# A change to a kernel

A Trainium2 kernel in raw Bass. Each change is traced through the code before it is run; then its result is given, and at the end why.

## The reference

~~~python
import numpy as np
import jax
import jax.numpy as jnp
def _softmax(x, axis=-1):
    return jax.nn.softmax(x, axis=axis)
def _gelu(x):
    return jax.nn.gelu(x, approximate=True)
def _silu(x):
    return jax.nn.silu(x)
def _sigmoid(x):
    return jax.nn.sigmoid(x)
def _layernorm(x, axis=-1, eps=1e-05):
    m = jnp.mean(x, axis=axis, keepdims=True)
    v = jnp.var(x, axis=axis, keepdims=True)
    return (x - m) / jnp.sqrt(v + eps)
def _scatter_add(tgt, idx, src, axis=0):
    return tgt.at[idx].add(src)
def _segment_sum(src, seg, n):
    return jax.ops.segment_sum(src, seg, n)
kernel_name = 'mk_adaln_d1_jaxref_r4_50fd78'
def setup_inputs(seed: int=0):
    np.random.seed(seed)
    _w = jnp.asarray
    def _L0_attn_setup():
        import jax, jax.numpy as jnp
        import numpy as np
        import math
        B, S, D = (4, 512, 256)
        H = 16
        HD = D // H
        DL = 64
        LAMBDA_DECAY = 0.01
        key = jax.random.key(seed)
        ks = jax.random.split(key, 8)
        sc = lambda fan_in: 1.0 / math.sqrt(fan_in)
        return {'x': jax.random.normal(ks[0], (B, S, D), dtype=jnp.float32), 'W_q': jax.random.normal(ks[1], (D, D), dtype=jnp.float32) * sc(D), 'W_k': jax.random.normal(ks[2], (D, D), dtype=jnp.float32) * sc(D), 'W_v': jax.random.normal(ks[3], (D, D), dtype=jnp.float32) * sc(D), 'W_o': jax.random.normal(ks[4], (D, D), dtype=jnp.float32) * sc(D), 'W_down_kv': jax.random.normal(ks[5], (D, DL), dtype=jnp.float32) * sc(D), 'W_up_k': jax.random.normal(ks[6], (DL, D), dtype=jnp.float32) * sc(DL), 'W_up_v': jax.random.normal(ks[7], (DL, D), dtype=jnp.float32) * sc(DL)}
    _L0_attn_in = _L0_attn_setup()
    def _L0_ffn_setup():
        import jax, jax.numpy as jnp
        import numpy as np
        BLOCK = 16
        _GRID = jnp.array([0.0, 0.5, 1.0, 1.5, 2.0, 3.0, 4.0, 6.0], dtype=jnp.float32)
        _MID = jnp.array([0.25, 0.75, 1.25, 1.75, 2.5, 3.5, 5.0], dtype=jnp.float32)
        def fp4_quant_dequant(x):
            shape = x.shape
            xb = x.reshape(shape[:-1] + (shape[-1] // BLOCK, BLOCK))
            scale = jnp.max(jnp.abs(xb), axis=-1, keepdims=True) / 6.0
            scale = jnp.maximum(scale, jnp.float32(1e-12))
            xn = xb / scale
            idx = jnp.searchsorted(_MID, jnp.abs(xn))
            q = _GRID[idx] * jnp.sign(xn) * scale
            return q.reshape(shape)
        def fp4_linear(x, w):
            xq = fp4_quant_dequant(x)
            wq = fp4_quant_dequant(w)
            return jnp.einsum('bsk,nk->bsn', xq, wq)
        key = jax.random.key(seed)
        k1, k2, k3, k4 = jax.random.split(key, 4)
        H, I = (256, 704)
        x = jax.random.normal(k1, (4, 1024, H), dtype=jnp.float32)
        w_gate = jax.random.normal(k2, (I, H), dtype=jnp.float32) * 0.02
        w_up = jax.random.normal(k3, (I, H), dtype=jnp.float32) * 0.02
        w_down = jax.random.normal(k4, (H, I), dtype=jnp.float32) * 0.02
        return {'x': x, 'w_gate': w_gate, 'w_up': w_up, 'w_down': w_down}
    _L0_ffn_in = _L0_ffn_setup()
    _L0_c = _w((lambda *s: np.random.randn(*s).astype(np.float32) * 0.05)(8, 256))
    _L0_wmod = _w((lambda *s: np.random.randn(*s).astype(np.float32) * 0.05)(256, 6 * 256) * 256 ** (-0.5))
    _d = {'L0_attn_x': _L0_attn_in['x'], 'L0_attn_W_q': _L0_attn_in['W_q'], 'L0_attn_W_k': _L0_attn_in['W_k'], 'L0_attn_W_v': _L0_attn_in['W_v'], 'L0_attn_W_o': _L0_attn_in['W_o'], 'L0_attn_W_down_kv': _L0_attn_in['W_down_kv'], 'L0_attn_W_up_k': _L0_attn_in['W_up_k'], 'L0_attn_W_up_v': _L0_attn_in['W_up_v'], 'L0_ffn_w_gate': _L0_ffn_in['w_gate'], 'L0_ffn_w_up': _L0_ffn_in['w_up'], 'L0_ffn_w_down': _L0_ffn_in['w_down'], 'L0_c': _L0_c, 'L0_wmod': _L0_wmod}
    _x0 = _d['L0_attn_x']
    _d['L0_attn_x'] = jax.random.normal(jax.random.fold_in(jax.random.key(seed), 1), (8, 1024, 256), dtype=_x0.dtype)
    del _x0
    return _d
def reference(L0_attn_x, L0_attn_W_q, L0_attn_W_k, L0_attn_W_v, L0_attn_W_o, L0_attn_W_down_kv, L0_attn_W_up_k, L0_attn_W_up_v, L0_ffn_w_gate, L0_ffn_w_up, L0_ffn_w_down, L0_c, L0_wmod):
    def _L0_attn_ref(x, W_q, W_k, W_v, W_o, W_down_kv, W_up_k, W_up_v):
        import jax, jax.numpy as jnp
        import numpy as np
        import math
        B, S, D = (4, 512, 256)
        H = 16
        HD = D // H
        DL = 64
        LAMBDA_DECAY = 0.01
        b, s, d = x.shape
        q = x @ W_q
        k = x @ W_k
        v = x @ W_v
        latent_kv = (k + v) @ W_down_kv
        k_rec = (latent_kv @ W_up_k).reshape(b, s, H, HD).transpose(0, 2, 1, 3)
        v_rec = (latent_kv @ W_up_v).reshape(b, s, H, HD).transpose(0, 2, 1, 3)
        qh = q.reshape(b, s, H, HD).transpose(0, 2, 1, 3)
        scores = jnp.einsum('bhqd,bhkd->bhqk', qh, k_rec) / math.sqrt(d)
        t = jnp.arange(s, dtype=jnp.float32)
        decay = jnp.exp(-LAMBDA_DECAY * jnp.abs(t[:, None] - t[None, :]))
        scores = scores * decay[None, None, :, :]
        attn = jax.nn.softmax(scores, axis=-1)
        out = jnp.einsum('bhqk,bhkd->bhqd', attn, v_rec)
        out = out.transpose(0, 2, 1, 3).reshape(b, s, d)
        return out @ W_o
    def _L0_ffn_ref(x, w_gate, w_up, w_down):
        import jax, jax.numpy as jnp
        import numpy as np
        BLOCK = 16
        _GRID = jnp.array([0.0, 0.5, 1.0, 1.5, 2.0, 3.0, 4.0, 6.0], dtype=jnp.float32)
        _MID = jnp.array([0.25, 0.75, 1.25, 1.75, 2.5, 3.5, 5.0], dtype=jnp.float32)
        def fp4_quant_dequant(x):
            shape = x.shape
            xb = x.reshape(shape[:-1] + (shape[-1] // BLOCK, BLOCK))
            scale = jnp.max(jnp.abs(xb), axis=-1, keepdims=True) / 6.0
            scale = jnp.maximum(scale, jnp.float32(1e-12))
            xn = xb / scale
            idx = jnp.searchsorted(_MID, jnp.abs(xn))
            q = _GRID[idx] * jnp.sign(xn) * scale
            return q.reshape(shape)
        def fp4_linear(x, w):
            xq = fp4_quant_dequant(x)
            wq = fp4_quant_dequant(w)
            return jnp.einsum('bsk,nk->bsn', xq, wq)
        gate = fp4_linear(x, w_gate)
        y = fp4_linear(x, w_up)
        h = jax.nn.silu(gate) * y
        return fp4_linear(h, w_down)
    x = L0_attn_x
    mod = (_silu(L0_c) @ L0_wmod).reshape(L0_c.shape[0], 6, 1, -1)
    sa, ca, ga, sb, cb, gb = (mod[:, 0], mod[:, 1], mod[:, 2], mod[:, 3], mod[:, 4], mod[:, 5])
    ga = (2 * (ga >= 0) - 1) * jnp.maximum(jnp.abs(ga), 0.25)
    gb = (2 * (gb >= 0) - 1) * jnp.maximum(jnp.abs(gb), 0.25)
    h = _layernorm(x, axis=-1) * (1 + ca) + sa
    x = x + ga * _L0_attn_ref(h, L0_attn_W_q, L0_attn_W_k, L0_attn_W_v, L0_attn_W_o, L0_attn_W_down_kv, L0_attn_W_up_k, L0_attn_W_up_v)
    h = _layernorm(x, axis=-1) * (1 + cb) + sb
    x = x + gb * _L0_ffn_ref(h, L0_ffn_w_gate, L0_ffn_w_up, L0_ffn_w_down)
    return x
_drawn_inputs = setup_inputs
def setup_inputs(seed=0):
    import zlib
    import numpy as np
    out = dict(_drawn_inputs(seed))
    spreads = {}
    factors = {'L0_attn_W_q': 8.0,
     'L0_attn_W_k': 6.599,
     'L0_attn_W_v': 6.954,
     'L0_attn_W_o': 4.923,
     'L0_attn_W_down_kv': 5.309,
     'L0_attn_W_up_k': 8.0,
     'L0_attn_W_up_v': 4.9,
     'L0_ffn_w_gate': 38.056,
     'L0_ffn_w_up': 32.363,
     'L0_ffn_w_down': 32.083,
     'L0_c': 4.258,
     'L0_wmod': 4.318}
    for name, (base, spread) in spreads.items():
        noise = np.random.default_rng([zlib.crc32(name.encode()), seed]).standard_normal(out[name].shape)
        drawn = base * np.exp(spread * noise) if base else spread * noise
        out[name] = jnp.asarray(drawn.astype(out[name].dtype))
    for name, factor in factors.items():
        out[name] = (out[name] * factor).astype(out[name].dtype)
    return out
~~~

## The kernel

This version passes the check below. Parts that the changes do not touch are left out, as marked.

~~~python
from contextlib import ExitStack
import concourse.bass as bass
from concourse import mybir
F32 = mybir.dt.float32
BF16 = mybir.dt.bfloat16
U32 = mybir.dt.uint32
ALU = mybir.AluOpType
ACT = mybir.ActivationFunctionType
AX = mybir.AxisListType
P = 128
B, S, D = 8, 1024, 256
H, HD, DL = 16, 16, 64
# ... lines 13 to 16 left out
TILES = S // P
HALF = 512
UH = 4
UNITS = H // UH
TERMS = 6
KROWS = TERMS * HD
# ... lines 23 to 26 left out
ROWS = KROWS + 3
TOEPLITZ = 2 * S - P
QUANT_STEPS = 10
# ... lines 30 to 37 left out
def setup_stage(nc, ctx, t, keep):
    st = ctx.enter_context(ExitStack())
    def sb(name, shape, dt):
        return st.enter_context(nc.sbuf_tensor(name, shape, dt))
    def sem(name):
        return st.enter_context(nc.semaphore(name))
# ... lines 44 to 57 left out
    block = st.enter_context(nc.Block())
    @block.sync
    def _(sp):
# ... lines 61 to 69 left out
        sp.dma_start(keep["ident"][:], t["ident"]).then_inc(weights_in, 16)
# ... lines 71 to 97 left out
    def _(dve):
# ... lines 99 to 110 left out
        nc.vector.tensor_scalar(keep["wq_s"][:], keep["wq"][:], float(D) ** -0.5, None, ALU.mult).then_inc(setup_done, 1)
        dve.wait_ge(setup_done, 4)
    st.close()
def project_stage(nc, ctx, t, keep):
    st = ctx.enter_context(ExitStack())
    TH = HALF // P
    BLOCKS = 8
    RING = 8
    def sb(name, shape, dt):
        return st.enter_context(nc.sbuf_tensor(name, shape, dt))
    def sem(name):
        return st.enter_context(nc.semaphore(name))
# ... lines 123 to 138 left out
    lat_ps = st.enter_context(nc.psum_tensor("lat_ps", [P, HALF], F32))
    v_ps = st.enter_context(nc.psum_tensor("v_ps", [P, HALF], F32))
# ... lines 141 to 151 left out
    parts_free = [sem(f"parts_free{i}") for i in range(RING)]
    v_free = [sem(f"v_free{i}") for i in range(2)]
    block = st.enter_context(nc.Block())
# ... lines 155 to 158 left out
    def _(sp):
# ... lines 160 to 165 left out
        def store(b, hf):
            for n in range(BLOCKS):
# ... lines 168 to 170 left out
                sp.dma_start(t["splits"][b, 2 * tensor + version, :, chunk * P:(chunk + 1) * P,
                                         hf * HALF:(hf + 1) * HALF].rearrange("t p c -> p t c"),
                             parts[:, n % RING]).then_inc(parts_free[n % RING], 16)
# ... lines 174 to 187 left out
        for i in range(RING):
            sp.wait_ge(parts_free[i], 16 * (1 + BLOCKS // RING * 2))
# ... lines 190 to 194 left out
        for i in range(RING):
            sp.wait_ge(parts_free[i], 16 * (1 + BLOCKS // RING * 2 * B))
# ... lines 197 to 199 left out
    def _(dve):
        dve.sem_inc(x_free, 2)
        dve.sem_inc(q_free, 1)
        dve.sem_inc(k_free, 1)
# ... lines 204 to 216 left out
        def normalise(b, hf):
# ... lines 218 to 224 left out
            dve.sem_inc(x_free, 1)
        def splits(b, hf):
            h = 2 * b + hf
            def scaled(n):
# ... lines 229 to 234 left out
                if n % 4 == 3:
                    dve.wait_ge(full_ready, BLOCKS * h + n + 1)
                    dve.sem_inc((q_free, k_free)[tensor], 1)
            def without_high(n):
                dve.wait_ge(high_ready, BLOCKS * h + n + 1)
                nc.vector.tensor_tensor(rest[:, n % RING, :], full[:, n % RING, :], parts[:, n % RING, 0, :],
# ... lines 241 to 259 left out
    @block.gpsimd
    def _(pool):
# ... lines 262 to 271 left out
        def low_parts(b, hf):
            for n in range(BLOCKS):
# ... lines 274 to 276 left out
                nc.gpsimd.tensor_tensor(parts[:, n % RING, 2, :], rest[:, n % RING, :], parts[:, n % RING, 1, :],
# ... lines 278 to 287 left out
    @block.tensor
    def _(pe):
        def turn(b, hf):
            h = 2 * b + hf
            pe.wait_ge(xhat_ready, TH * (h + 1))
            for i in range(TH):
                for k in range(DC):
                    mm = pe.transpose(xt_ps[:, k, i * P:(i + 1) * P], xhat[hf][:, i, k * P:(k + 1) * P],
                                      keep["ident"][:])
# ... lines 297 to 312 left out
        def project_kv(b, hf):
# ... lines 314 to 319 left out
            for i in range(TH):
                at = (v_ps, lat_ps)[i // 2][:, i % 2 * D:(i % 2 + 1) * D]
                mm = pe.matmul(at, lat_t[hf][:, i * P:(i + 1) * P], keep["wup_v"][:], start=True, stop=True)
                if i % 2 == 1:
                    mm.then_inc(v_ready, 1)
        def steps(b):
            for hf in range(2):
                project_q(b, hf)
                latent(b, hf)
                if later(b, hf, 1):
                    turn(*later(b, hf, 1))
                project_kv(b, hf)
        turn(0, 0)
# ... lines 333 to 335 left out
    @block.scalar
    def _(act):
        for i in range(RING):
            act.sem_inc(parts_free[i], 16)
        for i in range(2):
            act.sem_inc(v_free[i], 16 * UNITS)
        act.sem_inc(lat_free, 1)
        act.wait_ge(v_preset, 5)
        n_mod = DC * B
        def modulate(b, hf):
            h = 2 * b + hf
            count = held(act, h + 1)
            for k in range(DC):
                at = held(act, k * B + b)
# ... lines 350 to 352 left out
                nc.scalar.activation(h_t[hf][:, k, :], xt_ps[:, k, :], ACT.Identity,
                                     bias=keep["mod_cols"][:, bass.ds(at, 1)],
                                     scale=keep["mod_cols"][:, bass.ds(n_mod + at, 1)]).then_inc(h_ready, 1)
        def copy_latent(b, hf):
            h = 2 * b + hf
            act.wait_ge(lat_ready, h + 1)
            nc.scalar.activation(lat_t[hf][:], lat_ps[0:DL, :], ACT.Copy).then_inc(lat_copied, 1)
        def copy_v(b, hf):
            h = 2 * b + hf
            act.wait_ge(v_free[hf], 16 * UNITS * (b + 1))
            for i, bank in enumerate((v_ps, lat_ps)):
                act.wait_ge(v_ready, 2 * h + i + 1)
                nc.scalar.activation(
                    v_out[hf][:, 2 * i:2 * i + 2, :, 0:HD],
                    bank[:].rearrange("p (t h c) -> p t h c", t=2, h=H), ACT.Copy).then_inc(v_copied, 1)
            act.wait_ge(v_copied, 2 * (h + 1))
            act.sem_inc(lat_free, 1)
        def high(b, hf, n):
            h = 2 * b + hf
            act.wait_ge(full_ready, BLOCKS * h + n + 1)
            act.wait_ge(parts_free[n % RING], 16 * (BLOCKS // RING * h + n // RING + 1))
            nc.scalar.activation(parts[:, n % RING, 0, :], full[:, n % RING, :], ACT.Copy).then_inc(high_ready, 1)
        def middle(b, hf, n):
            act.wait_ge(rest_ready, BLOCKS * (2 * b + hf) + n + 1)
            nc.scalar.activation(parts[:, n % RING, 1, :], rest[:, n % RING, :], ACT.Copy).then_inc(middle_ready, 1)
# ... lines 378 to 395 left out
def load_stack(sp, t, dst, terms, b, u, version, loaded):
    for n, part in enumerate(terms):
        sp.dma_start(dst[n * HD:(n + 1) * HD],
                     t["splits"][b, version, part, u * UH * HD:(u + 1) * UH * HD, :].rearrange(
                         "(h d) s -> d h s", d=HD)).then_inc(loaded, 16)
def attend_stage(nc, ctx, t, w):
    st = ctx.enter_context(ExitStack())
    STEPS = 16
    MAX_TILES = UH * TILES
    PER_STEP = MAX_TILES // STEPS
    AHEAD = MAX_TILES // 2
    DIAG = 4
    SCORE_TILES = STEPS * UH
# ... lines 409 to 414 stand in the diff
    def sb(name, shape, dt):
        return st.enter_context(nc.sbuf_tensor(name, shape, dt))
    def sem(name):
        return st.enter_context(nc.semaphore(name))
    low = [[first[0:ROWS]] + [sb(f"{n}_low{i}", [ROWS, UH, S], BF16) for i in range(1, UNITS)]
           for n, first in zip("qk", w["first_low"])]
    up = [[sb(f"{n}_up{i}", [ROWS, UH, S], BF16) for i in range(2)] for n in "qk"]
    v = [sb(f"v{i}", [P, TILES, UH, VW], F32) for i in range(2)]
    probs = sb("probs", [P, PROBS, UH, HALF], F32)
    diag = sb("diag", [P, 2, UH, P], F32)
    shift = sb("shift", [P, 2, UH, HALF], F32)
    toeplitz = w["toeplitz"]
    diag_decay = sb("diag_decay", [P, P], F32)
    unread = sb("unread", [P, 2, S], BF16)
    row_max = sb("row_max", [P, 2, UH * TILES], F32)
    max_rest = sb("max_rest", [P, UH * TILES], F32)
    max_parts = sb("max_parts", [P, 3, UH * TILES], BF16)
    max_turned = sb("max_turned", [3 * UH * TILES, P], BF16)
    max_whole = sb("max_whole", [UH * TILES, P], F32)
    ident_bf = sb("ident_bf", [P, P], BF16)
    out_t = sb("out_t", [P, OUTS, HALF], F32)
# ... lines 436 to 446 stand in the diff
    const_loaded, minus_ones_set, ident_ready = sem("const_loaded"), sem("minus_ones_set"), sem("ident_ready")
    low_loaded = [w["first_low_loaded"]] + [sem(f"low_loaded{i}") for i in range(1, UNITS)]
    up_loaded = [sem(f"up_loaded{i}") for i in range(2)]
    v_loaded = [sem(f"v_loaded{i}") for i in range(2)]
# ... lines 451 to 467 stand in the diff
        return 2 * DIAG * unit + sum(is_diagonal(j) for j in range(g))
    def steps_back(b, u, g, n):
        return (b, u, g - n) if g >= n else (b if u > 0 else b - 1, (u - 1) % UNITS, g - n + STEPS)
    def steps_on(b, u, g):
        return (b, u, g + 1) if g < STEPS - 1 else (b if u < UNITS - 1 else b + 1, (u + 1) % UNITS, 0)
    def tiles_of(b, u, g, last):
        later = 1 if g < STEPS // 2 else 2
        if last and later == 1 or isinstance(b, int) and UNITS * b + u + later >= UNITS * B:
# ... lines 476 to 481 stand in the diff
        def load_low(b, u):
            load_stack(sp, t, low[0][u], Q_TERMS, b, u, Q_LOW, low_loaded[u])
            load_stack(sp, t, low[1][u], K_TERMS, b, u, K_LOW, low_loaded[u])
        def load_up(b, u):
            load_stack(sp, t, up[0][u % 2], Q_TERMS, b, u, Q_UP, up_loaded[u % 2])
            load_stack(sp, t, up[1][u % 2], K_TERMS, b, u, K_UP, up_loaded[u % 2])
        def load_v(b, u):
            sp.dma_start(v[u % 2][:].rearrange("p k h c -> p k (h c)"), t["v"][b, u]).then_inc(v_loaded[u % 2], 16)
        def load_max_rows(unit, u):
            sp.wait_ge(max_turn_copied, 2 * (unit + 1))
            n = UH * TILES
            for q in (low[0][u], up[0][u % 2]):
                for i in range(3):
                    sp.dma_start(q[KROWS + i:KROWS + i + 1].rearrange("o h (c q) -> o (h c) q", q=P),
                                 max_turned[i * n:(i + 1) * n, :]).then_inc(max_rows_loaded, 16)
            if unit > 0:
                sp.wait_ge(shift_loaded[1], 16 * unit)
            sp.dma_start(t["max_whole"], max_whole[:]).then_inc(max_stored, 16)
        def load_shift(unit, hf):
            sp.wait_ge(max_stored, 16 * (unit + 1))
            if unit > 0:
                sp.wait_ge(diag_shifted, 2 * DIAG * (unit - 1) + DIAG * (hf + 1))
            sp.dma_start(shift[:, hf], t["max_whole"].rearrange("(h c) q -> h (c q)", c=TILES)[
                :, hf * HALF:(hf + 1) * HALF].unsqueeze(0).broadcast_to([P, UH, HALF])).then_inc(shift_loaded[hf], 16)
        def store_out(unit, hf):
            b, u, n = unit // UNITS, unit % UNITS, 2 * unit + hf
            queries = slice(hf * HALF, (hf + 1) * HALF)
            sp.wait_ge(out_copied, n + 1)
            for h in range(UH):
                sp.dma_start(t["attn_t"][b, u * UH + h, :, queries],
                             out_t[h * VW:h * VW + HD, n % OUTS, :]).then_inc(out_stored[n % OUTS], 16)
            sp.dma_start(t["sums"][b, u * UH:(u + 1) * UH, queries],
                         out_t[HD:P:VW, n % OUTS, :]).then_inc(out_stored[n % OUTS], 16)
# ... lines 515 to 522 stand in the diff
                if unit > 0:
                    sp.wait_ge(pv_done, STEPS * unit)
                load_v((unit + 1) // UNITS, (unit + 1) % UNITS)
            if unit > 0:
                store_out(unit - 1, 1)
            store_out(unit, 0)
# ... lines 529 to 540 left out
        for at, source in enumerate((2, 5, 3, 4)):
            sp.dma_start(w["wmod_hi"][:, :, at, :], t["wmod"][:, source * D:(source + 1) * D].rearrange(
# ... lines 543 to 550 left out
        for unit in range(UNITS * B):
# ... lines 552 to 555 left out
    @block.gpsimd
    def _(pool):
        for i in range(UNITS):
            nc.gpsimd.memset(low[1][i][KROWS:KROWS + 3], -1.0).then_inc(minus_ones_set, 1)
        for i in range(2):
            nc.gpsimd.memset(up[1][i][KROWS:KROWS + 3], -1.0).then_inc(minus_ones_set, 1)
        pool.wait_ge(const_loaded, 16)
# ... lines 563 to 576 stand in the diff
            nc.gpsimd.tensor_tensor(diag[:, g % 2], diag[:, g % 2], shift[:, hf, :, at:at + P],
                                    ALU.subtract).then_inc(diag_shifted, 1)
        def unit_steps(unit):
            for g in range(DIAG):
                if unit < LATE:
                    decay_diagonal(unit, g)
                shift_diagonal(unit, g)
            for g in range(TILES + DIAG, STEPS):
                if unit < LATE:
                    decay_diagonal(unit, g)
                shift_diagonal(unit, g)
        for unit in range(UNITS * B):
            unit_steps(unit)
# ... lines 590 to 595 stand in the diff
                if i == 0:
                    pe.wait_ge(low_loaded[u], 16 * 2 * TERMS * (b + 1))
                bank_was_free(pe, maxima_done, unit, MAX_TILES, i)
            h, qb = i // TILES, i % TILES
            mm = pe.matmul(max_ps[:, i % 2, half * HALF:(half + 1) * HALF], low[0][u][0:KROWS, h, qb * P:(qb + 1) * P],
                           low[1][u][0:KROWS, h, half * HALF:(half + 1) * HALF], start=True, stop=True)
            if half == 1:
# ... lines 603 to 641 stand in the diff
            if g == 0:
                pe.wait_ge(v_loaded[u % 2], 16 * (unit // 2 + 1))
            if kb == 0:
# ... lines 645 to 651 stand in the diff
            mm.then_inc(pv_done, 1)
        def unit_steps(b, u, first, last):
            unit = UNITS * b + u
            for g in range(STEPS):
                ahead = tiles_of(b, u, g, last)
                for h, halves in enumerate(((0,), (1, 2), (3,), ())):
                    scores(b, u, g, h)
                    if ahead:
                        for j in halves:
# ... lines 661 to 667 stand in the diff
        def max_tiles(u, n):
            for i in range(n):
                for half in range(2):
                    max_tile(0, u, i, half)
        max_tiles(0, MAX_TILES)
        pe.wait_ge(minus_ones_set, UNITS + 2)
# ... lines 674 to 683 left out
        for g in range(STEPS - LAG, STEPS):
            values(B - 1, UNITS - 1, g)
    @block.scalar
    def _(act):
        def copy_out(unit, hf):
            n = 2 * unit + hf
            act.wait_ge(pv_done, TILES * (n + 1))
            if n >= OUTS:
# ... lines 692 to 712 stand in the diff
            unit = UNITS * b + u
            last = unit == UNITS * B - 1
            for g in range(STEPS):
                if not (first and g < PROBS):
# ... lines 717 to 730 stand in the diff
        for b in range(1, B):
            for u in range(UNITS):
                unit_steps(b, u, False)
        diagonal_exp(B - 1, UNITS - 1, STEPS - 1)
        copy_out(UNITS * B - 1, 1)
    @block.vector
    def _(dve):
        nc.vector.tensor_copy(ident_bf[:], w["ident"][:]).then_inc(ident_ready, 1)
        dve.wait_ge(const_loaded, 16)
        def maxima(b, u, i):
            at = S - P - i % TILES * P
# ... lines 742 to 744 left out
            nc.vector.tensor_tensor_reduce(unread[:, i % 2, :], max_ps[:, i % 2, :], toeplitz[:, at:at + S],
                                           1.0, -3.0e38, ALU.mult, ALU.max,
                                           row_max[:, u % 2, i:i + 1]).then_inc(maxima_done, 1)
        def split_maxima(b, u, part):
            unit, whole = UNITS * b + u, row_max[:, u % 2]
            if part == 0:
                dve.wait_ge(maxima_done, MAX_TILES * (unit + 1))
                nc.vector.tensor_copy(max_parts[:, 0, :], whole).then_inc(max_parts_ready, 1)
            elif part == 1:
                dve.wait_ge(max_parts_ready, 3 * unit + 1)
                nc.vector.tensor_tensor(max_rest[:], whole, max_parts[:, 0, :],
                                        ALU.subtract).then_inc(max_rest_ready, 1)
                nc.vector.tensor_tensor(max_parts[:, 1, :], whole, max_parts[:, 0, :],
                                        ALU.subtract).then_inc(max_parts_ready, 1)
            else:
                dve.wait_ge(max_rest_ready, unit + 1)
# ... lines 761 to 779 stand in the diff
        FREE_STEPS = STEPS + STEPS // 2
        def round_weights(step):
            pieces = len(weights) * QUANT_STEPS
# ... lines 783 to 790 stand in the diff
                              weight_scale).then_inc(weight_step, 1)
        def unit_steps(b, u, last):
            unit = UNITS * b + u
            following = (b, u + 1) if u < UNITS - 1 else (b + 1, 0)
            for g in range(STEPS):
                ahead = tiles_of(b, u, g, last)
                for i in range(PER_STEP):
                    if ahead:
# ... lines 799 to 806 stand in the diff
                    round_weights(STEPS * (u - UNITS) + g + FREE_STEPS)
        for i in range(MAX_TILES):
# ... lines 809 to 815 stand in the diff
            unit_steps(0, u, False)
        for b in range(1, B - 1):
            for u in range(UNITS):
                unit_steps(b, u, False)
        for u in range(UNITS):
            unit_steps(B - 1, u, u == UNITS - 1)
# ... lines 822 to 826 left out
def by_block(v):
    return v.unsqueeze(2).broadcast_to([P, v.shape[-1], FP4_BLOCK])
def quantise_step(nc, step, x, buf, scale_part):
# ... lines 830 to 835 left out
    if step == 1:
        return nc.vector.tensor_scalar(scale, amax, 1.0 / 6.0, 1e-12, ALU.mult, ALU.max)
    if step == 2:
        return nc.vector.reciprocal(inverse, scale)
    if step == 3:
        return nc.vector.tensor_scalar(lowered, inverse, 1.0 - 2.0 ** -24, None, ALU.mult)
    if step == 4:
        return nc.vector.tensor_tensor(in_blocks(unit_x), in_blocks(x), by_block(lowered), ALU.mult)
    if step == 5:
        return nc.vector.tensor_scalar(magic.bitcast(U32), unit_x.bitcast(U32), 0x7F800000, None, ALU.bitwise_and)
    if step == 6:
        return nc.vector.tensor_scalar(magic, magic, 1.0, 1.5 * 2.0 ** 22, ALU.max, ALU.mult)
# ... lines 848 to 851 left out
    return nc.vector.tensor_tensor(in_blocks(x), in_blocks(unit_x), by_block(scale), ALU.mult)
def scale_step(nc, step, x, unit_x, scale_part, floor):
# ... lines 854 to 857 left out
    if step == 1:
        return nc.vector.scalar_tensor_tensor(scale, amax, 1.0 / 6.0, floor[:, 0:n], ALU.mult, ALU.max)
    if step == 2:
        return nc.vector.reciprocal(inverse, scale)
    return nc.vector.scalar_tensor_tensor(in_blocks(unit_x), in_blocks(x), 1.0 - 2.0 ** -24, by_block(inverse),
                                          ALU.mult, ALU.mult)
def feed_setup_stage(nc, ctx, t, w):
    st = ctx.enter_context(ExitStack())
    def sb(name, shape, dt):
        return st.enter_context(nc.sbuf_tensor(name, shape, dt))
    def sem(name):
        return st.enter_context(nc.semaphore(name))
# ... lines 870 to 879 left out
    row_ps = st.enter_context(nc.psum_tensor("row_ps", [P, 2, 2, HALF], F32))
    mod_ps = st.enter_context(nc.psum_tensor("wmod_ps", [P, 2, HALF], F32))
    turn_ps = st.enter_context(nc.psum_tensor("wturn_ps", [P, 2, HALF], F32))
# ... lines 883 to 887 left out
    block = st.enter_context(nc.Block())
    MOD_STEPS, SCALINGS = 6, 3
    GU_GROUPS = [(k, j) for k in range(DC) for j in range(0, GC, 4)]
    @block.sync
# ... lines 892 to 897 left out
    @block.gpsimd
    def _(pool):
        nc.gpsimd.tensor_copy(select[:], w["ident"][0:B, 0:B].unsqueeze(2).broadcast_to([B, B, P])
                              ).then_inc(select_ready, 1)
    @block.tensor
    def _(pe):
# ... lines 904 to 910 left out
        for i in range(IC):
# ... lines 912 to 914 left out
            for k in range(DC):
                mm = pe.transpose(turn_ps[0:r, n % 2, k * P:(k + 1) * P], wdn[:, k, i * P:i * P + r], w["ident"][:])
            mm.then_inc(w_turned, 1)
            n += 1
        for k, j0 in GU_GROUPS:
            pe.wait_ge(w_copied, n - 1)
            for j in range(j0, min(j0 + 4, GC)):
                mm = pe.transpose(turn_ps[:, n % 2, (j - j0) * P:(j - j0 + 1) * P], wgu[:, j, k * P:(k + 1) * P],
                                  w["ident"][:])
# ... lines 924 to 937 left out
    @block.scalar
    def _(act):
        def copy_rows(b):
            act.wait_ge(rows_ready, b + 1)
            nc.scalar.activation(w["rows"][:, b].rearrange("p a n -> p (a n)"), row_ps[:, b % 2, 1, :],
                                 ACT.Copy).then_inc(rows_copied, 1)
        n = 0
        for i in range(IC):
            r = P if i < IC - 1 else LAST_I
            act.wait_ge(w_turned, n + 1)
            nc.scalar.activation(wd_t[0:r, i, :], turn_ps[0:r, n % 2, 0:D], ACT.Copy).then_inc(w_copied, 1)
            n += 1
        for k, j0 in GU_GROUPS:
            j1 = min(j0 + 4, GC)
            act.wait_ge(w_turned, n + 1)
            nc.scalar.activation(w["wgu_t"][:, k, j0 * P:j1 * P], turn_ps[:, n % 2, 0:(j1 - j0) * P],
                                 ACT.Copy).then_inc(w_copied, 1)
# ... lines 955 to 957 left out
    @block.vector
    def _(dve):
        dve.wait_ge(mod_ready, 1)
        gates = mod_ps[0:B, 0, :].rearrange("p (a n) -> p a n", a=2)
        nc.vector.tensor_scalar(sign[:], gates, 0.0, 2.0, ALU.is_ge, ALU.mult).then_inc(mod_step, 1)
# ... lines 963 to 965 left out
        nc.vector.tensor_scalar(mod[:, 3, :], mod_ps[0:B, 1, D:2 * D], -1.0, -1.0, ALU.mult, ALU.add).then_inc(mod_step, 1)
        dve.wait_ge(mod_step, 4)
        nc.vector.tensor_tensor(size[:], gates, sign[:], ALU.mult).then_inc(mod_step, 1)
        dve.wait_ge(mod_step, 5)
        nc.vector.scalar_tensor_tensor(mod[:, 0:2, :], size[:], 0.25, sign[:], ALU.max, ALU.mult).then_inc(mod_step, 1)
# ... lines 971 to 975 left out
        for b in range(B):
            dve.wait_ge(rows_ready, b + 1)
            ga, gb = row_ps[:, b % 2, 0, 0:D], row_ps[:, b % 2, 0, D:2 * D]
            nc.vector.tensor_tensor(w["wo_g"][:, b], wo[:], ga.unsqueeze(1).broadcast_to([P, DC, D]),
                                    ALU.mult).then_inc(gated, 1)
            nc.vector.tensor_tensor(w["wd_g"][:, b, 0:full], wd_t[:, 0:full, :],
                                    gb.unsqueeze(1).broadcast_to([P, full, D]), ALU.mult).then_inc(gated, 1)
            nc.vector.tensor_tensor(w["wd_g"][0:LAST_I, b, full], wd_t[0:LAST_I, full, :], gb[0:LAST_I],
                                    ALU.mult).then_inc(gated, 1)
        dve.wait_ge(gated, SCALINGS * B)
    st.close()
def feed_stage(nc, ctx, t, w):
    st = ctx.enter_context(ExitStack())
# ... lines 989 to 999 left out
    def sb(name, shape, dt):
        return st.enter_context(nc.sbuf_tensor(name, shape, dt))
    def sem(name):
        return st.enter_context(nc.semaphore(name))
# ... lines 1004 to 1049 left out
    block = st.enter_context(nc.Block())
# ... lines 1051 to 1062 left out
    def _(sp):
        def load(b, i):
# ... lines 1065 to 1072 left out
            for k in range(DC):
                sp.dma_start(inverse_in[i % 4][:, k, :], t["inverse"][b, k * heads:(k + 1) * heads, tokens].unsqueeze(
                    1).broadcast_to([heads, HD, P])).then_inc(tile_loaded[i % 4], 16)
# ... lines 1076 to 1137 left out
    def _(act):
        for i in range(2):
            act.sem_inc(y_free[i], 16)
        def copy_turned(b, i):
            act.wait_ge(h2_turned, TILES * b + i + 1)
            nc.scalar.activation(turned[i % 2][:].rearrange("p k n -> p (k n)"), turn_ps[:, 0:DC * P],
                                 ACT.Copy).then_inc(turned_copied, 1)
# ... lines 1145 to 1151 left out
        def normalise(b, i):
# ... lines 1153 to 1157 left out
            nc.scalar.activation(normed[:], centred[:], ACT.Copy, scale=rstd[:]).then_inc(normed_ready, 1)
# ... lines 1159 to 1178 left out
        def copy_hidden(b, i):
# ... lines 1180 to 1182 left out
            nc.scalar.activation(hid_t[i % 2][:, 0:full, :].rearrange("p c n -> p (c n)"),
                                 hid_ps[:, 0:full * P], ACT.Copy).then_inc(hid_copied, 1)
            nc.scalar.activation(hid_t[i % 2][0:LAST_I, full, :], hid_ps[0:LAST_I, full * P:(full + 1) * P],
                                 ACT.Copy).then_inc(hid_copied, 1)
# ... lines 1187 to 1210 left out
    def _(pool):
# ... lines 1212 to 1217 left out
        def normalise_attention(b, i):
# ... lines 1219 to 1223 left out
            nc.gpsimd.tensor_tensor(attn[i % 2][:], attn_in[i % 4][:], inverse_in[i % 4][:],
                                    ALU.mult).then_inc(attn_ready, 1)
# ... lines 1226 to 1228 left out
        def modulate(b, i):
# ... lines 1230 to 1235 left out
            nc.gpsimd.tensor_tensor(scaled[:], normed[:], w["rows"][:, b, 1, :], ALU.mult).then_inc(scaled_ready, 1)
# ... lines 1237 to 1239 left out
        def input_product(b, i):
            n = TILES * b + i
            pool.wait_ge(h2_step, H2_STEPS * (n + 1))
            nc.gpsimd.tensor_tensor(in_blocks(h2[i % 4][:]), in_blocks(h2_buf[i % 2][0][:]),
                                    by_block(h2_scale[i % 2][:, 1, :]), ALU.mult).then_inc(h2_done, 1)
        def hidden_product(b, i):
# ... lines 1246 to 1250 left out
            nc.gpsimd.tensor_tensor(in_blocks(hid[i % 2][:]), in_blocks(unit_x[:]),
                                    by_block(hid_scale[i % 2][:, 1, :]), ALU.mult).then_inc(hid_done, 1)
# ... lines 1253 to 1265 left out
    def _(dve):
        dve.sem_inc(down_free, 1)
# ... lines 1268 to 1304 left out
        def hidden(b, i):
# ... lines 1306 to 1309 left out
            nc.vector.tensor_tensor(hid[i % 2][:], gu_ps[:, FF:GU], silu[:], ALU.mult).then_inc(hid_ready, 1)
# ... lines 1311 to 1353 left out
def block_kernel(nc, x, wq, wk, wv, wo, w_down_kv, w_up_k, w_up_v, w_gate, w_up, w_down, c, wmod,
                 ident, decay_rows, toeplitz, diag_decay, out, stages="spaf"):
# ... lines 1356 to 1364 left out
    t["max_whole"] = nc.dram_tensor("max_whole_dram", (UH * TILES, P), F32, kind="Internal").ap()
    with ExitStack() as ctx:
        def sb(stack, name, shape, dt=F32):
            return stack.enter_context(nc.sbuf_tensor(name, shape, dt))
        w = {"ident": sb(ctx, "ident_sb", [P, P]), "silu_c": sb(ctx, "silu_c", [P, DC, B]),
             "wgu": sb(ctx, "wgu", [P, GC, D]), "wdn": sb(ctx, "wdn", [P, DC, FF]),
             "wmod_hi": sb(ctx, "wmod_hi", [P, DC, 4, D])}
# ... lines 1372 to 1423 left out
~~~

## The check

Each version is built for the chip and then run in the instruction-level simulator with its race detector on. The run must end, and the outputs must be finite and agree with the reference within bounds. A version can fail by a data race, a semaphore race, a deadlock, NaN or inf, wrong values, a read of memory that it has not written, or a refusal by the build. The simulator fills memory that was never written with NaN and refuses most reads of bytes that still belong to an earlier tile.

## Change 1, to the kernel above

~~~diff
--- before.py
+++ after.py
@@ -409,6 +409,7 @@
     LAG = 2
     PROBS = 4
     DIAG_EXP = 1
+    RING = 3
     LATE = UNITS * B - 2
     OUTS = 4
     OUT_STORES = UH + 1
@@ -436,11 +437,8 @@
     weight_buf = [first[:].rearrange("p h s -> p (h s)").bitcast(F32) for first in w["first_low"]]
     weight_scale = weight_buf[0][:, GU:GU + 4 * (GU // FP4_BLOCK)].rearrange("p (a n) -> p a n", a=4)
     max_ps = st.enter_context(nc.psum_tensor("max_ps", [P, 2, S], F32))
-    score_ps = st.enter_context(nc.psum_tensor("score_ps", [P, 2, HALF], F32))
-    side_ps = st.enter_context(nc.psum_tensor("side_ps", [P, UH, P], F32))
+    score_ps = st.enter_context(nc.psum_tensor("score_ps", [P, RING, HALF], F32))
     pv_ps = st.enter_context(nc.psum_tensor("pv_ps", [P, HALF], F32))
-    turned_max = side_ps[0:3 * UH * TILES, 0, 0:P // 2].bitcast(BF16)
-    turned_whole = side_ps[0:UH * TILES, 1, :]
     weights_loaded, weight_step = sem("weights_loaded"), sem("weight_step")
     wmod_loaded = sem("wmod_loaded")
     max_stored, shift_loaded = sem("max_stored"), [sem(f"shift_loaded{i}") for i in range(2)]
@@ -451,17 +449,31 @@
     max_rows_loaded = sem("max_rows_loaded")
     max_scores_ready, max_parts_ready, max_rest_ready = (
         sem("max_scores_ready"), sem("max_parts_ready"), sem("max_rest_ready"))
-    max_turn_ready, max_turn_copied = sem("max_turn_ready"), sem("max_turn_copied")
-    scores_ready, pv_done = sem("scores_ready"), sem("pv_done")
-    diag_ready, diag_copied, diag_decayed, diag_shifted, diag_exp_done = (
-        sem("diag_ready"), sem("diag_copied"), sem("diag_decayed"), sem("diag_shifted"), sem("diag_exp_done"))
+    max_turn_copied = sem("max_turn_copied")
+    ring_ready, ring_drained, pv_done = sem("ring_ready"), sem("ring_drained"), sem("pv_done")
+    diag_decayed, diag_shifted, diag_exp_done = sem("diag_decayed"), sem("diag_shifted"), sem("diag_exp_done")
     out_copied = sem("out_copied")
     out_stored = [sem(f"out_stored{i}") for i in range(OUTS)]
-    maxima_done, exp_done = sem("maxima_done"), sem("exp_done")
+    maxima_done = sem("maxima_done")
     block = st.enter_context(nc.Block())
+    def ring_order_table():
+        return {tile: i for i, tile in enumerate(ring_order())}
     def bank_was_free(eng, done, unit, per_unit, i):
         if not (isinstance(unit, int) and per_unit * unit + i < 2):
             eng.wait_ge(done, per_unit * unit + i - 1)
+    def ring_order():
+        yield "turn", 0
+        yield "diagonal", 0, 0
+        for unit in range(UNITS * B):
+            for g in range(STEPS):
+                for h in range(UH):
+                    yield "score", unit, g, h
+                    if h == 1 and g < STEPS - 1 and is_diagonal(g + 1):
+                        yield "diagonal", unit, g + 1
+                    if h == 1 and g == STEPS - 1 and unit < UNITS * B - 1:
+                        yield "diagonal", unit + 1, 0
+                if g == 9 and unit < UNITS * B - 1:
+                    yield "turn", unit + 1
     def is_diagonal(g):
         return g % TILES // DIAG == g // TILES
     def diagonals_before(unit, g):
@@ -476,6 +488,7 @@
             return None
         first = (g * PER_STEP + AHEAD) % MAX_TILES
         return (b, u + later, first) if u + later < UNITS else (b + 1, (u + later) % UNITS, first)
+    ring_at = ring_order_table()
     @block.sync
     def _(sp):
         sp.dma_start(diag_decay[:], t["diag_decay"]).then_inc(const_loaded, 16)
@@ -515,8 +528,7 @@
         def step(unit):
             nonlast = unit < UNITS * B - 1
             if unit > 0:
-                sp.wait_ge(exp_done, SCORE_TILES * unit)
-                sp.wait_ge(diag_copied, 2 * DIAG * unit)
+                sp.wait_ge(ring_drained, ring_at["score", unit, 0, 0])
                 load_shift(unit, 1)
             if nonlast:
                 load_up((unit + 1) // UNITS, (unit + 1) % UNITS)
@@ -563,14 +575,14 @@
         pool.wait_ge(minus_ones_set, UNITS + 2)
         def decay_diagonal(unit, g):
             n = diagonals_before(unit, g)
-            pool.wait_ge(diag_copied, n + 1)
+            pool.wait_ge(ring_drained, ring_at["diagonal", unit, g] + 1)
             if n > 0:
                 pool.wait_ge(diag_shifted, n)
             nc.gpsimd.tensor_tensor(diag[:, g % 2], diag[:, g % 2], diag_decay[:].unsqueeze(1).broadcast_to([P, UH, P]),
                                     ALU.mult).then_inc(diag_decayed, 1)
         def shift_diagonal(unit, g):
             n, hf, at = diagonals_before(unit, g), g // TILES, g % DIAG * P
-            pool.wait_ge(diag_copied if unit >= LATE else diag_decayed, n + 1)
+            pool.wait_ge(diag_decayed, n + 1)
             if n > 0:
                 pool.wait_ge(diag_shifted, n)
             pool.wait_ge(shift_loaded[hf], 16 * (unit + 1))
@@ -590,6 +602,11 @@
     @block.tensor
     def _(pe):
         pe.wait_ge(ident_ready, 1)
+        def ring_free(*tile):
+            at = ring_at[tile]
+            if at >= RING:
+                pe.wait_ge(ring_drained, at - RING + 1)
+            return at % RING
         def max_tile(b, u, i, half):
             unit = UNITS * b + u
             if half == 0:
@@ -603,39 +620,37 @@
                 mm.then_inc(max_scores_ready, 1)
         def turn_maxima(unit):
             pe.wait_ge(max_parts_ready, 3 * (unit + 1))
-            if unit > 0:
-                pe.wait_ge(diag_copied, 2 * DIAG * unit - DIAG)
-            pe.transpose(turned_max, max_parts[:].rearrange("p t n -> p (t n)"), ident_bf[:])
-            pe.transpose(turned_whole, row_max[:, unit % 2], w["ident"][:]).then_inc(max_turn_ready, 1)
+            bank = score_ps[:, ring_free("turn", unit), :]
+            pe.transpose(bank[0:3 * UH * TILES, 0:P // 2].bitcast(BF16),
+                         max_parts[:].rearrange("p t n -> p (t n)"), ident_bf[:])
+            pe.transpose(bank[0:UH * TILES, P:2 * P], row_max[:, unit % 2], w["ident"][:]).then_inc(ring_ready, 1)
         def scores(b, u, g, h):
             hf, kb = g // TILES, g % TILES
-            unit, i = UNITS * b + u, UH * g + h
+            unit = UNITS * b + u
             if g == 0 and h == 0:
                 pe.wait_ge(up_loaded[u % 2], 16 * 2 * TERMS * (2 * b + u // 2 + 1))
                 pe.wait_ge(max_rows_loaded, 16 * 6 * (unit + 1))
             q0, q1 = hf * HALF, (hf + 1) * HALF
             turn = max(q0, min(kb * P, q1))
             ks = slice(kb * P, (kb + 1) * P)
-            bank_was_free(pe, exp_done, unit, SCORE_TILES, i)
+            slot = ring_free("score", unit, g, h)
             if turn > q0:
-                mm = pe.matmul(score_ps[:, i % 2, 0:turn - q0], up[1][u % 2][:, h, ks],
+                mm = pe.matmul(score_ps[:, slot, 0:turn - q0], up[1][u % 2][:, h, ks],
                                up[0][u % 2][:, h, q0:turn], start=True, stop=True)
             if is_diagonal(g):
                 turn += P
             if q1 > turn:
-                mm = pe.matmul(score_ps[:, i % 2, turn - q0:HALF], low[1][u][:, h, ks],
+                mm = pe.matmul(score_ps[:, slot, turn - q0:HALF], low[1][u][:, h, ks],
                                low[0][u][:, h, turn:q1], start=True, stop=True)
-            mm.then_inc(scores_ready, 1)
+            mm.then_inc(ring_ready, 1)
         def diagonals(b, u, g):
             unit, kb = UNITS * b + u, g % TILES
             ks = slice(kb * P, (kb + 1) * P)
-            if g == 0 and unit == 0 or g == TILES + DIAG and unit < UNITS * B - 1:
-                pe.wait_ge(max_turn_copied, 2 * (unit + 1 + (g > 0)))
-            pe.wait_ge(diag_copied, diagonals_before(unit, g))
+            slot = ring_free("diagonal", unit, g)
             for h in range(UH):
-                mm = pe.matmul(side_ps[:, h, :], low[1][u][0:KROWS, h, ks], low[0][u][0:KROWS, h, ks],
+                mm = pe.matmul(score_ps[:, slot, h * P:(h + 1) * P], low[1][u][0:KROWS, h, ks], low[0][u][0:KROWS, h, ks],
                                start=True, stop=True)
-            mm.then_inc(diag_ready, 1)
+            mm.then_inc(ring_ready, 1)
         def values(b, u, g):
             hf, kb = g // TILES, g % TILES
             unit = UNITS * b + u
@@ -645,7 +660,7 @@
                 pe.wait_ge(out_copied, 2 * unit + hf)
             if is_diagonal(g):
                 pe.wait_ge(diag_exp_done, diagonals_before(unit, g + 1))
-            pe.wait_ge(exp_done, SCORE_TILES * unit + UH * (g + 1))
+            pe.wait_ge(ring_drained, ring_at["score", unit, g, UH - 1] + 1)
             for h in range(UH):
                 mm = pe.matmul(pv_ps[h * VW:(h + 1) * VW, :], v[u % 2][:, kb, h, :], probs[:, g % PROBS, h, :],
                                start=(kb == 0), stop=(kb == TILES - 1))
@@ -661,7 +676,8 @@
                             max_tile(ahead[0], ahead[1], ahead[2] + j // 2, j % 2)
                     if h == 1 and is_diagonal((g + 1) % STEPS) and not (last and g == STEPS - 1):
                         diagonals(*steps_on(b, u, g))
-                if not (first and g < LAG):
+                if g % 2 == 1 and not (first and g < LAG):
+                    values(*steps_back(b, u, g, LAG + 1))
                     values(*steps_back(b, u, g, LAG))
                 if g == 9 and not last:
                     turn_maxima(unit + 1)
@@ -692,21 +708,34 @@
                 act.wait_ge(out_stored[n % OUTS], 16 * OUT_STORES * (n // OUTS))
             nc.scalar.activation(out_t[:, n % OUTS, :], pv_ps[:], ACT.Copy).then_inc(out_copied, 1)
         def exp(unit, g, h):
-            i = UH * g + h
+            at = ring_at["score", unit, g, h]
             first = P if is_diagonal(g) and g % DIAG == 0 else 0
             end = HALF - P if is_diagonal(g) and g % DIAG == DIAG - 1 else HALF
-            act.wait_ge(scores_ready, SCORE_TILES * unit + i + 1)
-            nc.scalar.activation(probs[:, g % PROBS, h, first:end], score_ps[:, i % 2, first:end],
-                                 ACT.Exp).then_inc(exp_done, 1)
+            act.wait_ge(ring_ready, at + 1)
+            nc.scalar.activation(probs[:, g % PROBS, h, first:end], score_ps[:, at % RING, first:end],
+                                 ACT.Exp).then_inc(ring_drained, 1)
         def copy_diagonal(b, u, g):
-            n = diagonals_before(UNITS * b + u, g)
-            act.wait_ge(diag_ready, n + 1)
+            n, at = diagonals_before(UNITS * b + u, g), ring_at["diagonal", UNITS * b + u, g]
+            act.wait_ge(ring_ready, at + 1)
             if n >= 2:
                 act.wait_ge(diag_exp_done, n - 1)
-            nc.scalar.activation(diag[:, g % 2], side_ps[:], ACT.Copy).then_inc(diag_copied, 1)
+            nc.scalar.activation(diag[:, g % 2].rearrange("p h n -> p (h n)"), score_ps[:, at % RING, :],
+                                 ACT.Copy).then_inc(ring_drained, 1)
+        def copy_turned(unit):
+            at = ring_at["turn", unit]
+            bank = score_ps[:, at % RING, :]
+            act.wait_ge(ring_ready, at + 1)
+            if unit > 0:
+                act.wait_ge(max_rows_loaded, 16 * 6 * unit)
+                act.wait_ge(max_stored, 16 * unit)
+            nc.scalar.activation(max_turned[:], bank[0:3 * UH * TILES, 0:P // 2].bitcast(BF16),
+                                 ACT.Copy).then_inc(max_turn_copied, 1)
+            nc.scalar.activation(max_whole[:], bank[0:UH * TILES, P:2 * P], ACT.Copy).then_inc(max_turn_copied, 1)
+            act.wait_ge(max_turn_copied, 2 * (unit + 1))
+            act.sem_inc(ring_drained, 1)
         def diagonal_exp(b, u, g):
             unit, at = UNITS * b + u, g % DIAG * P
-            act.wait_ge(exp_done, SCORE_TILES * unit + UH * (g + 1))
+            act.wait_ge(ring_drained, ring_at["score", unit, g, UH - 1] + 1)
             act.wait_ge(diag_shifted, diagonals_before(unit, g + 1))
             nc.scalar.activation(probs[:, g % PROBS, :, at:at + P], diag[:, g % 2], ACT.Exp).then_inc(diag_exp_done, 1)
         def unit_steps(b, u, first):
@@ -717,14 +746,17 @@
                     act.wait_ge(pv_done, STEPS * unit + g - PROBS + 1)
                 for h in range(UH):
                     exp(unit, g, h)
+                    if h == 0 and g == 2 and not first:
+                        copy_out(unit - 1, 1)
+                    if h == 0 and g == TILES + 2:
+                        copy_out(unit, 0)
+                    if h == 1 and is_diagonal((g + 1) % STEPS) and not (last and g == STEPS - 1):
+                        copy_diagonal(*steps_on(b, u, g))
                     if h == DIAG_EXP and not (first and g == 0) and is_diagonal((g - 1) % STEPS):
                         diagonal_exp(*steps_back(b, u, g, 1))
-                if is_diagonal((g + 1) % STEPS) and unit + (g == STEPS - 1) < LATE:
-                    copy_diagonal(*steps_on(b, u, g))
-                if g == 1 and not first:
-                    copy_out(unit - 1, 1)
-                if g == TILES + 1:
-                    copy_out(unit, 0)
+                if g == 9 and not last:
+                    copy_turned(unit + 1)
+        copy_turned(0)
         copy_diagonal(0, 0, 0)
         for u in range(UNITS):
             unit_steps(0, u, u == 0)
@@ -761,19 +793,10 @@
                 dve.wait_ge(max_parts_ready, 3 * unit + 2)
                 nc.vector.tensor_tensor(max_parts[:, 2, :], max_rest[:], max_parts[:, 1, :],
                                         ALU.subtract).then_inc(max_parts_ready, 1)
-        def copy_turned(unit):
-            dve.wait_ge(max_turn_ready, unit + 1)
-            dve.wait_ge(max_rows_loaded, 16 * 6 * unit)
-            if unit > 0:
-                dve.wait_ge(max_stored, 16 * unit)
-            nc.vector.tensor_copy(max_turned[:], turned_max).then_inc(max_turn_copied, 1)
-            nc.vector.tensor_copy(max_whole[:], turned_whole).then_inc(max_turn_copied, 1)
         def decay_diagonal(b, u, g):
-            n = diagonals_before(UNITS * b + u, g)
-            dve.wait_ge(diag_ready, n + 1)
-            dve.wait_ge(diag_exp_done, n - 1)
-            nc.vector.tensor_tensor(diag[:, g % 2], side_ps[:], diag_decay[:].unsqueeze(1).broadcast_to([P, UH, P]),
-                                    ALU.mult).then_inc(diag_copied, 1)
+            dve.wait_ge(ring_drained, ring_at["diagonal", UNITS * b + u, g] + 1)
+            nc.vector.tensor_tensor(diag[:, g % 2], diag[:, g % 2], diag_decay[:].unsqueeze(1).broadcast_to([P, UH, P]),
+                                    ALU.mult).then_inc(diag_decayed, 1)
         gu = w["wgu"][:].rearrange("p k n -> p (k n)")
         weights = (w["wdn"][:].rearrange("p k n -> p (k n)"), gu[:, 0:GU], gu[:, GU:2 * GU])
         SPLIT_AT = ((7, 1), (8, 0), (8, 1))
@@ -783,8 +806,7 @@
             for n in range(pieces * step // FREE_STEPS, pieces * (step + 1) // FREE_STEPS):
                 if n == 0:
                     dve.wait_ge(weights_loaded, 16 * 5)
-                    dve.wait_ge(exp_done, SCORE_TILES * (UNITS * (B - 1) + 1))
-                    dve.wait_ge(diag_copied, 2 * DIAG * (UNITS * (B - 1) + 1))
+                    dve.wait_ge(ring_drained, ring_at["score", UNITS * (B - 1) + 1, 0, 0])
                 else:
                     dve.wait_ge(weight_step, n)
                 quantise_step(nc, n % QUANT_STEPS, weights[n // QUANT_STEPS], weight_buf,
@@ -799,8 +821,6 @@
                         maxima(ahead[0], ahead[1], ahead[2] + i)
                     if not last and (g, i) in SPLIT_AT:
                         split_maxima(*following, SPLIT_AT.index((g, i)))
-                    if not last and (g, i) == (10, 0):
-                        copy_turned(unit + 1)
                 if is_diagonal((g + 1) % STEPS) and LATE <= unit + (g == STEPS - 1) < UNITS * B:
                     decay_diagonal(*steps_on(b, u, g))
                 if not ahead:
@@ -809,7 +829,6 @@
             maxima(0, 0, i)
         for i in range(3):
             split_maxima(0, 0, i)
-        copy_turned(0)
         for i in range(AHEAD):
             maxima(0, 1, i)
         for u in range(UNITS):
~~~

### Trace

1. Hunks in order.
- Constants: `RING = 3` is added in `attend_stage`.
- PSUM: `score_ps` grows from 2 to 3 banks; `side_ps` (1 bank) and its two views go.
- Semaphores: `max_turn_ready`, `scores_ready`, `diag_ready`, `diag_copied` and `exp_done` go; `ring_ready` and `ring_drained` come.
- `ring_order`, `ring_order_table` and `ring_at` number every score, diagonal and turn tile.
- sync: `step` waits on `ring_drained`.
- gpsimd: `decay_diagonal` waits on `ring_drained`; `shift_diagonal` always waits on `diag_decayed`.
- tensor: `ring_free`; turns, scores and diagonals all write `score_ps[:, slot]`; `values` is called in pairs at odd `g`.
- scalar: `exp`, `copy_diagonal` and a new `copy_turned` drain the ring. `copy_diagonal` moves to `h == 1`; the `copy_out` calls move one step later.
- vector: `copy_turned` goes; `decay_diagonal` works in place on `diag` and increments `diag_decayed`; `round_weights` waits on `ring_drained`.

2. PSUM space. `max_ps` is 2 x 1024 x 4 = 8 KiB, four banks; `score_ps` is three banks; `pv_ps` is one. The total is eight, as before (4 + 2 + 1 + 1). Each ring slot is 512 fp32, one bank. Four diagonal blocks of 128 columns fill a slot. A turn uses fp32 columns 0 to 63 (as BF16) and 128 to 255. It fits.

3. Operands. ScalarE may read PSUM in any dtype at element alignment by the Trainium skill's PSUM page, so the bf16 read in `copy_turned` is legal; both destinations are SBUF. `diag` is in SBUF, so the in-place `tensor_tensor` operations have legal operands on GpSimd and VectorE.

4. Does the tensor queue issue tiles in `ring_order`? For unit 0 the table gives turn = 0, diagonal(0,0) = 1, score(0,0) = 2, score(0,1) = 3, diagonal(0,1) = 4, score(0,2) = 5, score(0,3) = 6, score(1,0) = 7, score(1,1) = 8, diagonal(0,2) = 9. In `unit_steps`, `scores(b, u, g, h)` comes first, and `diagonals(*steps_on(b, u, g))` follows at `h == 1`; the turn follows `values` at `g == 9`. At `g == 15`, `(g + 1) % STEPS` is 0, a diagonal, matching `"diagonal", unit + 1, 0`. The loop agrees with the table. The prelude in lines 674 to 683 is left out.

5. The paired `values`. At g = 1 of a later unit the calls are steps 14 and 15 of the previous unit; at g = 3 they are 0 and 1; at g = 15 they are 12 and 13; the printed tail does 14 and 15. Every step appears once, in order. Can `probs` block? `exp` at g = 6 needs `pv_done` for step 2, issued at the end of tensor step 5, and that step needs only drains up to about score(5,0). Step 5's exps need step 1, issued at tensor step 3. No cycle comes from this pairing. `copy_out(unit, 0)` at g = 10 needs step 7, issued at tensor step 9, ahead of score(10,0), so that also closes.

6. Scalar order against the ring. At `h == 1` the scalar code runs `exp(unit, g, 1)`, then `copy_diagonal` of step g+1, then `exp` for h = 2. This matches the table, so `ring_drained` counts in table order. `copy_turned` waits on `max_turn_copied` for both copies before its `act.sem_inc`, so that increment does not run ahead of its own reads.

7. The waits inside the moved `copy_diagonal`. It has
`if n >= 2: act.wait_ge(diag_exp_done, n - 1)`,
since `diag[:, g % 2]` has two slots and diagonal n overwrites diagonal n-2. Where does the exponential of n-2 sit relative to the new call site? The `h` body now reads, in order:
`if h == 1 and is_diagonal((g + 1) % STEPS) ...: copy_diagonal(*steps_on(b, u, g))`
`if h == DIAG_EXP and ... is_diagonal((g - 1) % STEPS): diagonal_exp(*steps_back(b, u, g, 1))`.
`DIAG_EXP` is 1, so both fire in the same iteration with the copy first.

8. First trips by hand, unit 0, `first` true.
- Prelude: `copy_turned(0)`, then `copy_diagonal(0, 0, 0)` with n = 0, no `diag_exp_done` wait.
- g = 0, h = 1: `copy_diagonal(0, 0, 1)`, n = 1, no such wait. `diagonal_exp` is skipped by `not (first and g == 0)`.
- g = 1, h = 0 and h = 1: `exp` of ring tiles 7 and 8. Then `copy_diagonal(0, 0, 2)`: `diagonals_before(0, 2)` = 1 + 1 = 2, so n = 2 and the wait is `diag_exp_done >= 1`.
- `diag_exp_done` is still 0. Its only printed increment is on the activation in `diagonal_exp`, and the first such call, `diagonal_exp(0, 0, 0)`, is the next statement on the same scalar stream, behind this wait.

9. Could anything else raise `diag_exp_done`? No printed line on another engine does. A preset would defeat `values`, which waits for `diagonals_before(unit, g + 1)`, 1 for step 0, to mean that one exponential has finished. Could ScalarE pass the wait? The Trainium skill's PSUM page gives ScalarE a strict FIFO queue, and a wait in the scalar stream precedes the later activation. So the scalar stream waits on itself. In the old code the copy stood after the `h` loop, behind `diagonal_exp` of the step before, which is what made `n - 1` reachable.

10. Consequence. `ring_drained` stops at 9 (tiles 0 to 8). Tensor can issue through ring index 11, then its `ring_free` for index 12 asks for 10. Gpsimd waits for diagonal(0,2) at 10, and later values never finish. Nothing frees the scalar stream. The pattern recurs on every later run: diagonal (30,0), n = 240, would wait for count 239, the exponential of (29,14), also placed after it.

11. Remaining place: `diag_decayed` now has two incrementers. At the LATE boundary the vector engine may increment for diagonal 240 before gpsimd's decay of 239 completes, and `shift_diagonal(29, 15)` waits for 240. The copy's wait covers only exponential 238, so a mixed count looks possible there. It lies at units 29 and 30, which execution does not reach.

12. Ranking. The self-wait at unit 0, g = 1 is certain on every schedule and comes before the late `diag_decayed` ambiguity. The forecast is a deadlock, with the scalar stream held at `copy_diagonal(0, 0, 2)`.

Verdict before the run: it deadlocks (chance of passing: 3 in 100).

### Result

The version produced NaN or inf.

~~~text
NonfiniteError: dt.float32@score_ps_set+512:[[1536, 128], [1, 512]]_acted has 7343 nonfinite elements, 11.20452880859375%
~~~

## Trying a fix

The message names 512 columns from offset 512, row step 1536: all of slot 1 in the three-bank `score_ps`. Before the trace's self-wait, `exp(0, 1, 0)` drains ring tile 7 there. `turn += P` leaves columns 128 to 255 unwritten by `scores`, yet `exp` reads all 512. Those columns hold raw, unshifted `diagonals(0, 0, 1)`, tile 4, whose exponentials overflow; 7343 fits in their 16384 elements. Sharing `score_ps` in `diagonals` set this off: formerly the hole held shifted scores. `exp` must skip every hole; writing fillers would need extra matmuls. Trace steps 8 and 11 found two later faults: `diagonal_exp` must precede `copy_diagonal`, and the vector engine's late decay must wait for earlier `diag_decayed` increments. Both are mended too.

~~~diff
--- before.py
+++ after.py
@@ -709,10 +709,12 @@
             nc.scalar.activation(out_t[:, n % OUTS, :], pv_ps[:], ACT.Copy).then_inc(out_copied, 1)
         def exp(unit, g, h):
-            at = ring_at["score", unit, g, h]
-            first = P if is_diagonal(g) and g % DIAG == 0 else 0
-            end = HALF - P if is_diagonal(g) and g % DIAG == DIAG - 1 else HALF
+            at, hole = ring_at["score", unit, g, h], g % DIAG * P
+            pieces = ((0, hole), (hole + P, HALF)) if is_diagonal(g) else ((0, HALF),)
             act.wait_ge(ring_ready, at + 1)
-            nc.scalar.activation(probs[:, g % PROBS, h, first:end], score_ps[:, at % RING, first:end],
-                                 ACT.Exp).then_inc(ring_drained, 1)
+            for first, end in pieces:
+                if first < end:
+                    drained = nc.scalar.activation(probs[:, g % PROBS, h, first:end],
+                                                   score_ps[:, at % RING, first:end], ACT.Exp)
+            drained.then_inc(ring_drained, 1)
         def copy_diagonal(b, u, g):
             n, at = diagonals_before(UNITS * b + u, g), ring_at["diagonal", UNITS * b + u, g]
@@ -751,8 +753,8 @@
                     if h == 0 and g == TILES + 2:
                         copy_out(unit, 0)
+                    if h == DIAG_EXP and not (first and g == 0) and is_diagonal((g - 1) % STEPS):
+                        diagonal_exp(*steps_back(b, u, g, 1))
                     if h == 1 and is_diagonal((g + 1) % STEPS) and not (last and g == STEPS - 1):
                         copy_diagonal(*steps_on(b, u, g))
-                    if h == DIAG_EXP and not (first and g == 0) and is_diagonal((g - 1) % STEPS):
-                        diagonal_exp(*steps_back(b, u, g, 1))
                 if g == 9 and not last:
                     copy_turned(unit + 1)
@@ -796,4 +798,5 @@
         def decay_diagonal(b, u, g):
             dve.wait_ge(ring_drained, ring_at["diagonal", UNITS * b + u, g] + 1)
+            dve.wait_ge(diag_decayed, diagonals_before(UNITS * b + u, g))
             nc.vector.tensor_tensor(diag[:, g % 2], diag[:, g % 2], diag_decay[:].unsqueeze(1).broadcast_to([P, UH, P]),
                                     ALU.mult).then_inc(diag_decayed, 1)
~~~

Every column that `exp` reads is now written by its own tile, and `diagonal_exp` fills the hole in `probs` before `values` reads it. The exponential of diagonal n - 2 precedes the copy that waits for it, and ring order is unchanged. At n = 240 the vector engine waits for 240 earlier decays. The new risk is that the first of two pieces carries no increment, so one count relies on in-order scalar completion. The left-out tensor prelude remains unseen. Chance of passing: 80 in 100.

The patched version passed the check.

The run confirms that the three hunks together let the version end with finite, agreeing outputs; it was not run on a chip. The patch cures the stale read and the self-wait. No run tested the `diag_decayed` wait alone, so that hunk is not proven. The ring and paired `values` stay; given up are the single activation for middle diagonal steps and the copy's place ahead of `diagonal_exp`.

## Why change 1 failed

The deciding rule, that an activation result must be finite, comes from the message. Before the change `side_ps` kept raw diagonals apart, so only score tiles used the two score banks.

The second rule is the one of step 9: a wait in a stream cannot be met by an increment that stands behind it in the same stream.

On a chip the overflowed values would not reach the output: `diagonal_exp` waits for the step's last score to be drained and rewrites that `probs` block, and `values` waits for `diag_exp_done`. The self-wait would hold the scalar stream there too (not run).

The trace in hindsight. The miss is at step 8, though what it counts is true: it says "g = 1, h = 0 and h = 1: `exp` of ring tiles 7 and 8" and passes on to the wait. It did not ask whether that score's own matmuls had written every column that `exp` reads. The kept line `end = HALF - P if is_diagonal(g) and g % DIAG == DIAG - 1 else HALF` beside `turn += P` shows the hole, and step 2 had already noted that a diagonal fills a whole slot.

The forecast of step 12, and with it the verdict, is therefore wrong, though the self-wait does come before the `diag_decayed` ambiguity as it says: the exp of tile 7 precedes `copy_diagonal(0, 0, 2)` on the same scalar stream.

The self-wait of steps 7 to 10 recounts correctly (n = 2, wait for 1, producer behind it) and would have stopped the kernel next; no run shows it alone. The patched version swaps the two calls. It also adds a wait for the shared count of step 11.

To carry over. When tiles of different kinds are merged into one PSUM ring, compare the columns each reader takes with the columns its own tile writes, and for any gap work out which earlier tile in that slot left its values there.
